# A change to a kernel

A Trainium2 kernel in raw Bass. Each change is traced through the code before it is run; then its result is given, and at the end why.

## The inputs

The reference program's inputs, by name, type and shape:

~~~text
x: float32 [64, 128, 256]
ctx_1024: float32 [64, 128, 256]
L0_xattn_W_q: float32 [256, 256]
L0_xattn_b_q: float32 [256]
L0_xattn_W_k: float32 [256, 256]
L0_xattn_b_k: float32 [256]
L0_xattn_W_v: float32 [256, 256]
L0_xattn_b_v: float32 [256]
L0_xattn_W_out: float32 [256, 256]
L0_xattn_b_out: float32 [256]
L0_ffn_W1: float32 [8, 256, 1024]
L0_ffn_b1: float32 [8, 1024]
L0_ffn_W2: float32 [8, 512, 256]
L0_ffn_b2: float32 [8, 256]
L0_ffn_Wr: float32 [256, 8]
L0_ffn_br: float32 [8]
~~~

## The kernel

This version passes the check below. Parts that the changes do not touch are left out, as marked.

~~~python
from contextlib import ExitStack
import concourse.bass as bass
from concourse import mybir
F32 = mybir.dt.float32
F32R = mybir.dt.float32r
BF16 = mybir.dt.bfloat16
I32 = mybir.dt.int32
U32 = mybir.dt.uint32
ALU = mybir.AluOpType
ACT = mybir.ActivationFunctionType
AX_X = mybir.AxisListType.X
P = 128
D = 256
KC = D // P
H = 16
DH = D // H
E = 8
TOPK = 2
F = 512
FC = F // P
EPS = 1e-5
SCALE = DH ** -0.5
GB = 4
LB = 8
HC = 4
NCH = H // HC
ROW = 272
TOK, GATE = D, D + 1
EB = 2 * P
ET = EB // P
C_ID, C_TRI, C_ONE, C_I8, C_BASE, C_THR, C_BLK, C_T8, C_P, C_PAR, C_END = 0, 128, 256, 384, 392, 400, 464, 608, 672, 673, 675
C_BQ, C_BK, C_BV, C_WR, C_ALL = 675, 677, 679, 681, 700
DT = 32
LG, RK = D, D + 32
def sizes(NB):
    T = NB * P
    REG = T + EB
    NBLK = (T * TOPK + E * (EB - 1)) // EB
    return T, REG, NBLK
def moe_layer(nc, x, ctxT, wqT, wkT, wvT, woT, bo, w1, b1, w2, b2, br, cst, out):
    NB = x.shape[0]
    T, REG, NBLK = sizes(NB)
    NI = NB // LB
    assert NB % LB == 0 and NI >= 3
    xs = nc.dram_tensor("routed_rows", (E * REG + EB, ROW), F32, kind="Internal").ap()
    outer = ExitStack()
    with outer:
        def sem(name):
            return outer.enter_context(nc.semaphore(name))
        bank = [outer.enter_context(nc.psum_tensor(f"bank{i}", [P, 512], F32)) for i in range(8)]
        consts = outer.enter_context(nc.sbuf_tensor("consts", [P, C_ALL], F32))
        cm = outer.enter_context(nc.sbuf_tensor("routed_before", [P, GB + 1, E], BF16))
        ones_bf = outer.enter_context(nc.sbuf_tensor("ones_bf", [P, P], BF16))
# ... lines 54 to 59 left out
def attention(nc, sem, bank, consts, ident, ones_bf, cm, s_const, s_carry, NB, NI, REG, xs,
              x, ctxT, wqT, wkT, wvT, woT, bo, br, cst, out):
    def real(t):
        return 0 <= t < NB
    def count(t, per=1, done=None):
        return t * per + (per if done is None else done)
    def groups(t, per=1):
        return (t // GB + 1) * per
    def pairs(t, per=1):
        return (t // 2 + 1) * per
    with ExitStack() as ctx:
        def sb(name, shape, dt):
            return ctx.enter_context(nc.sbuf_tensor(name, shape, dt))
        w_in = sb("w_in", [P, 4, KC, D], F32)
# ... lines 74 to 76 left out
        bob = sb("bo_rows", [P, D], F32)
# ... lines 78 to 87 left out
        st1 = sb("ln1_stats", [P, 2, 6], F32)
# ... lines 89 to 104 left out
        ct = sb("ctx_by_token", [P, NCH, P // DT, DT], F32)
# ... lines 106 to 136 left out
        tokf = sb("token_f", [P, LB], F32)
        s_w = sem("weights_loaded"); s_wh = sem("weights_hi"); s_wl = sem("weights_lo"); s_set = sem("setup_done"); s_bvr = sem("bv_columns"); s_wn = [sem(f"weight{n}_loaded") for n in range(4)]; s_bvo = sem("bv_projected"); s_bo = sem("bo_complete"); s_bke = sem("bk_masked")
        s_ldx = [sem(f"x_loaded{i}") for i in range(LB)]
        s_ldc = [sem(f"ctx_loaded{i}") for i in range(2)]; s_chi = sem("ctx_hi_part"); s_clo = sem("ctx_lo_part")
        s_ldr = [sem(f"xres_loaded{i}") for i in range(2)]
        s_st1 = sem("ln1_stats_done"); s_pr1 = sem("ln1_rstd_parts"); s_pr2 = sem("ln2_rstd_parts"); s_mv1 = sem("ln1_mv_done"); s_ve1 = sem("ln1_ve_done")
        s_rs1 = sem("ln1_rstd_done"); s_xn = sem("ln1_done")
        s_xT = sem("xT_done"); s_xh = sem("xT_hi_done"); s_xl = sem("xT_lo_done")
        s_qk = sem("qk_proj_done"); s_ev = sem("qk_copied")
        s_vm = sem("v_proj_done"); s_v = sem("v_done")
        s_s = sem("scores_done"); s_mx = sem("max_done"); s_nmh = sem("max_hi_done"); s_nm = sem("minus_max_done")
        s_mt = sem("max_T_done"); s_mT = sem("max_T_copied"); s_mrow = [sem(f"max_rows_loaded{i}") for i in range(2)]
# ... lines 149 to 155 left out
        s_top = sem("top_vals_done"); s_ix = sem("top_idx_done"); s_ixf = sem("top_idx_f_done"); s_oh = sem("onehot_done")
        s_mask = sem("mask_done"); s_gd = sem("gate_diff_done"); s_ge = sem("gate_exp_done")
        s_gden = sem("gate_den_done"); s_g1 = sem("gate1_done"); s_g2 = sem("gate2_done"); s_gg = sem("gates_oh_done")
        s_rk = sem("rank_done"); s_tp = sem("rank_read"); s_dsel = sem("dest_sel_done"); s_dstf = sem("dest_f_done")
        s_route = sem("routing_done"); s_zero = sem("v_zeroed"); s_zro = sem("zeros_set"); s_ones = sem("ones_set"); s_sc = sem("rows_scattered"); s_free = sem("row_buffers_free")
        block = ctx.enter_context(nc.Block())
        def run(before, slot):
            before()
            for t in range(NB + GB + 2):
                slot(t)
        @block.sync
        def _(sp):
            def load_x(t):
                if real(t - LB):
                    sp.wait_ge(s_xn, count(t - LB))
                sp.dma_start(x_in[:, t % LB, :], x[t]).then_inc(s_ldx[t % LB], 16)
            def load_c(g):
                if g >= 2:
                    sp.wait_ge(s_clo, KC * (g - 1))
                sp.dma_start(c_in[:, g % 2], ctxT[g]).then_inc(s_ldc[g % 2], 16)
            def before():
                for t in range(2):
                    load_x(t)
                sp.dma_start(consts[:], cst).then_inc(s_const, 16)
                for t in range(2, 4):
                    load_x(t)
                load_c(0)
                for t in range(4, LB):
                    load_x(t)
                load_c(1)
                for dst, b in ((bob, bo), (brb, br)):
                    sp.dma_start(dst[:], b.rearrange("(o n) -> o n", o=1).to_broadcast([P, b.shape[0]])).then_inc(s_w, 16)
                for t in range(LB, LB + 6):
                    load_x(t)
                load_c(2)
            def slot(t):
                if real(t - 3):
                    sp.wait_ge(s_x2, count(t - 3))
                    sp.dma_start(out[(t - 3) * P:(t - 2) * P, :], x2[:, (t - 3) % 2, :]).then_inc(s_x2d[(t - 3) % 2], 16)
                if real(t - 1):
                    if real(t - 3):
                        sp.wait_ge(s_xb, count(t - 3))
                    sp.dma_start(xres[:, (t - 1) % 2, :], x[t - 1]).then_inc(s_ldr[(t - 1) % 2], 16)
                if real(t + 14):
                    load_x(t + 14)
                if t % GB == 0 and real(t + 3 * GB):
                    load_c(t // GB + 3)
                if real(t):
                    sp.wait_ge(s_mT, count(t))
                    for part in range(2):
                        sp.dma_start(nmr[part:part + 97:32, t % 2, :],
                                     nmT[H * part:H * (part + 1), t % 2, :]).then_inc(s_mrow[t % 2], 16)
# ... lines 208 to 211 left out
        def _(pe):
            mm = nc.tensor.matmul
            def split3(dst, a_hi, a_lo, b_hi, b_lo):
                n = len(a_hi)
                for c in range(n):
                    mm(dst, a_hi[c], b_hi[c], start=(c == 0), stop=False)
                    mm(dst, a_hi[c], b_lo[c], start=False, stop=False)
                    last = mm(dst, a_lo[c], b_hi[c], start=False, stop=(c == n - 1))
                return last
            def to_T(t, bk):
                pe.wait_ge(s_xn, count(t))
                for c in range(KC):
                    last = nc.tensor.transpose(bk[:, c * P:(c + 1) * P], xn[:, t % LB, c * P:(c + 1) * P], ident)
                last.then_inc(s_xT, 1)
            def qk_proj(g, o, bk):
                par = g % 2
                if o == 0:
                    pe.wait_ge(s_xl, GB * (g + 1))
                if o == 2:
                    pe.wait_ge(s_clo, KC * (g + 1))
                w, c0, src = (0 if o < 2 else 1), (o % 2) * P, (0 if o < 2 else KC)
                split3(bk[:, :],
                       [w_hi[:, w, c, c0:c0 + P] for c in range(KC)], [w_lo[:, w, c, c0:c0 + P] for c in range(KC)],
                       [t_hi[:, par, src + c, :] for c in range(KC)], [t_lo[:, par, src + c, :] for c in range(KC)]
                       ).then_inc(s_qk, 1)
            def v_proj(t, bk):
                q, par = t % GB, (t // GB) % 2
                pe.wait_ge(s_clo, KC * (t // GB + 1))
                sl = slice(q * P, (q + 1) * P)
                split3(bk[:, 0:D],
                       [t_hi[:, par, KC + c, sl] for c in range(KC)], [t_lo[:, par, KC + c, sl] for c in range(KC)],
                       [w_hi[:, 2, c, :] for c in range(KC)], [w_lo[:, 2, c, :] for c in range(KC)]
                       ).then_inc(s_vm, 1)
            def scores(t):
                g, par, sl = t // GB, (t // GB) % 2, slice((t % GB) * P, (t % GB + 1) * P)
                q_T = (qT0[:, g % 3, sl], qT1[:, g % 2, sl])
                if t % GB == 0:
                    pe.wait_ge(s_ev, GB * (t // GB + 1))
                if real(t - 2):
                    pe.wait_ge(s_exp, count(t - 2, NCH))
                for c in range(KC):
                    for b in range(NCH):
                        rows = slice(32 * b, 32 * (b + 1))
                        last = mm(bank[b][:, c * 2 * P:(c + 1) * 2 * P].rearrange("p (e n) -> p e n", e=2),
                                  q_T[c][rows, :], kT[rows, par, c, :, sl], start=True, stop=True)
                        if c == KC - 1:
                            last.then_inc(s_s, 1)
            def scores_T(t):
                g, par, sl = t // GB, (t // GB) % 2, slice((t % GB) * P, (t % GB + 1) * P)
                q_T = (qT0[:, g % 3, sl], qT1[:, g % 2, sl])
                pe.wait_ge(s_mrow[t % 2], pairs(t, 32))
                if real(t + 1):
                    pe.wait_ge(s_mx, count(t + 1, NCH))
                else:
                    pe.wait_ge(s_exp, count(t - 1, NCH))
                for b in range(NCH):
                    mm(bank[b][:, :], ones_bf[32 * b:32 * b + 2, :], nmr[32 * b:32 * b + 2, t % 2, :], start=True, stop=False)
                for r in range(HC):
                    c, e = r // 2, r % 2
                    for b in range(NCH):
                        rows = slice(32 * b, 32 * (b + 1))
                        last = mm(bank[b][:, r * P:(r + 1) * P], kT[rows, par, c, e, sl], q_T[c][rows, :],
                                  start=False, stop=(r == HC - 1))
                        if r == HC - 1:
                            last.then_inc(s_st, 1)
            def pv(t, b):
                pe.wait_ge(s_exp, count(t, NCH, b + 1))
                if b == 0:
                    pe.wait_ge(s_v, count(t))
                    if real(t - 1):
                        pe.wait_ge(s_ct, count(t - 1))
                    if real(t - 3):
                        pe.wait_ge(s_lgt, count(t - 3))
                    if t % GB == 0 and real(t - 8):
                        pe.wait_ge(s_tp, groups(t - 8))
                for r in range(HC):
                    last = mm(bank[4][32 * r:32 * r + 32, b * P:(b + 1) * P], va[:, t % LB, HC * b + r, :],
                              pT[:, b, r * P:(r + 1) * P], start=True, stop=True)
                last.then_inc(s_pv, 1)
            def before():
                pe.wait_ge(s_const, 16)
                for q in range(GB):
                    to_T(q, bank[q])
                pe.wait_ge(s_wl, 2)
                for o in range(4):
                    qk_proj(0, o, bank[4 + o])
                for q in range(GB):
                    pe.wait_ge(s_xl, q + 1)
                    to_T(GB + q, bank[q])
                pe.wait_ge(s_wl, 4)
                for q in range(GB):
                    pe.wait_ge(s_ev, q + 1)
                    v_proj(q, bank[4 + q])
                pe.wait_ge(s_bvr, 1)
                pe.wait_ge(s_v, 2)
                for c in range(KC):
                    last = mm(bank[5][:, 0:D], ct[:, c].rearrange("p t m -> p (t m)"), w_in[:, 3, c, :],
                              start=(c == 0), stop=(c == KC - 1))
                last.then_inc(s_bvo, 1)
                pe.wait_ge(s_set, 1)
                pe.wait_ge(s_ones, 1)
                pe.wait_ge(s_v, GB)
                pe.wait_ge(s_xl, LB)
                to_T(LB, bank[6])
            def slot(t):
                q, g = t % GB, t // GB + 1
                if real(t):
                    scores(t)
                if real(GB * g):
                    if real(t - 1):
                        pe.wait_ge(s_mT, count(t - 1))
                    else:
                        pe.wait_ge(s_bo, 1)
                    qk_proj(g, q, bank[5])
                if real(t - 4):
                    pe.wait_ge(s_n2, count(t - 4))
                    pe.wait_ge(s_ct, min(t - 1, NB))
                    if not real(t - 2):
                        pe.wait_ge(s_lgt, count(t - 5))
                        if q == 2 and real(t - 10):
                            pe.wait_ge(s_tp, groups(t - 10))
                    for c in range(KC):
                        last = nc.tensor.transpose(bank[4][:, c * P:(c + 1) * P],
                                                   xr[:, (t - 4) % LB, c * P:(c + 1) * P], ident)
                    last.then_inc(s_t3, 1)
                if real(t - 3):
                    pe.wait_ge(s_cl, count(t - 3))
                    pe.wait_ge(s_v, min(t + 4, NB))
                    split3(bank[7][:, 0:D], [ch[:, c, :] for c in range(KC)], [cl[:, c, :] for c in range(KC)],
                           [w_hi[:, 3, c, :] for c in range(KC)], [w_lo[:, 3, c, :] for c in range(KC)]
                           ).then_inc(s_out, 1)
                if q == 1 and real(t - 9):
                    pe.wait_ge(s_carry, groups(t - 9, GB + 1))
                    pe.wait_ge(s_ct, min(t - 1, NB))
                    if real(t - 4):
                        pe.wait_ge(s_nT, count(t - 4))
                    mm(bank[4][:, RK:RK + GB * E], tri_bf[:], mask[:].rearrange("p b e -> p (b e)"), start=True, stop=False)
                    mm(bank[4][:, RK:RK + GB * E], ones_bf[:], cm[:, 0:GB, :].rearrange("p b e -> p (b e)"),
                       start=False, stop=True).then_inc(s_rk, 1)
                if real(t - 4):
                    pe.wait_ge(s_nT, count(t - 4))
                    for c in range(KC):
                        last = mm(bank[4][:, LG:LG + E], nT[:, c, :], wrs[:, c, :], start=(c == 0), stop=(c == KC - 1))
                    last.then_inc(s_lg, 1)
                if real(t - 1):
                    scores_T(t - 1)
                if real(t + 4):
                    if real(t - 3):
                        pe.wait_ge(s_x2, count(t - 3))
                    else:
                        pe.wait_ge(s_v, t + 4)
                    v_proj(t + 4, bank[7])
                if real(t):
# ... lines 365 to 371 left out
                if real(t + 9):
                    pe.wait_ge(s_xl, t + 9)
                    to_T(t + 9, bank[6])
                if real(t - 1):
# ... lines 376 to 379 left out
        def _(act):
            def xT_hi(t, bk):
                q, par = t % GB, (t // GB) % 2
                act.wait_ge(s_xT, count(t))
                if q == 0 and real(t - LB):
                    act.wait_ge(s_qk, GB * (t // GB - 1))
                nc.scalar.activation(t_hi[:, par, 0:KC, q * P:(q + 1) * P],
                                     bk[:, 0:D].rearrange("p (c n) -> p c n", c=KC), ACT.Copy).then_inc(s_xh, 1)
            def ctx_hi(g, c):
                act.wait_ge(s_ldc[g % 2], (g // 2 + 1) * 16)
                act.wait_ge(s_vm, GB * (g - 1))
                nc.scalar.activation(t_hi[:, g % 2, KC + c, :], c_in[:, g % 2, c, :], ACT.Copy).then_inc(s_chi, 1)
# ... lines 392 to 406 left out
            def v_rows(t, bk):
                act.wait_ge(s_vm, count(t))
                if real(t - LB):
                    act.wait_ge(s_pv, count(t - LB, NCH))
                nc.scalar.activation(va[:, t % LB, :, 0:DH], bk[:, 0:D].rearrange("p (h d) -> p h d", h=H),
                                     ACT.Copy).then_inc(s_v, 1)
            def ln1_norm(t):
                k, h = (t // 2) % 2, t % 2
                act.wait_ge(s_rs1, pairs(t))
                if real(t - LB):
                    act.wait_ge(s_xT, count(t - LB))
                nc.scalar.activation(xn[:, t % LB, :], x_in[:, t % LB, :], ACT.Identity,
                                     bias=nb1[:, k, h:h + 1], scale=rs1[:, k, h:h + 1]).then_inc(s_xn, 1)
            def exps(t, b):
                act.wait_ge(s_st, count(t, NCH, b + 1))
                if real(t - 1):
                    act.wait_ge(s_pv, count(t - 1, NCH, b + 1))
                nc.scalar.activation(pT[:, b, :], bank[b][:, :], ACT.Exp, scale=SCALE).then_inc(s_exp, 1)
            def w_part_hi(n):
                act.wait_ge(s_wn[n], 16)
                nc.scalar.activation(w_hi[:, n], w_in[:, n], ACT.Copy).then_inc(s_wh, 1)
            def before():
                for n, w in enumerate((wqT, wkT, wvT, woT)):
                    act.dma_start(w_in[:, n], w.rearrange("(c p) n -> p c n", p=P)).then_inc(s_wn[n], 16)
                ln1_norm(0)
                ln1_norm(1)
                w_part_hi(0)
                ln1_norm(2)
                ln1_norm(3)
                w_part_hi(1)
                for q in range(GB):
                    xT_hi(q, bank[q])
                w_part_hi(2)
                ln1_norm(4)
                ln1_norm(5)
                w_part_hi(3)
                ln1_norm(6)
                ln1_norm(7)
                act.wait_ge(s_bke, 1)
                for o in range(4):
                    qk_out(0, o, bank[4 + o])
                for q in range(GB):
                    xT_hi(GB + q, bank[q])
                act.wait_ge(s_ones, 1)
                for q in range(GB):
                    v_rows(q, bank[4 + q])
                ln1_norm(LB)
                xT_hi(LB, bank[6])
                ln1_norm(LB + 1)
                act.wait_ge(s_chi, 2 * KC)
            def slot(t):
                q, g = t % GB, t // GB + 1
                if real(t - 4):
                    act.wait_ge(s_rs2, count(t - 4))
                    if real(t - 4 - LB):
                        act.wait_ge(s_free, count(t - 4 - LB))
                    nc.scalar.activation(xr[:, (t - 4) % LB, 0:D], x2[:, t % 2, :], ACT.Identity,
                                         bias=nb2[:, t % 2:t % 2 + 1], scale=rs2[:, t % 2:t % 2 + 1]).then_inc(s_n2, 1)
                if real(t - 4):
                    act.wait_ge(s_t3, count(t - 4))
                    if real(t - 5):
                        act.wait_ge(s_lg, count(t - 5))
                    nc.scalar.activation(nT[:].rearrange("p c n -> p (c n)"), bank[4][:, 0:D], ACT.Copy).then_inc(s_nT, 1)
                if real(GB * g):
                    qk_out(g, q, bank[5])
                if q == 0 and real(t - 8):
                    act.wait_ge(s_gd, groups(t - 8))
                    nc.scalar.activation(ge[:], gd[:], ACT.Exp).then_inc(s_ge, 1)
                if real(t - 1):
                    for b in range(NCH):
                        exps(t - 1, b)
                if real(t):
                    act.wait_ge(s_mt, count(t))
                    if real(t - 2):
                        act.wait_ge(s_mrow[t % 2], pairs(t - 2, 32))
                    nc.scalar.activation(nmT[:, t % 2, :], bank[5][0:2 * H, 0:P // 2].bitcast(BF16),
                                         ACT.Copy).then_inc(s_mT, 1)
                if real(t - 2):
                    act.wait_ge(s_cT, count(t - 2))
                    if real(t - 3):
                        act.wait_ge(s_out, count(t - 3))
                    nc.scalar.activation(ch[:], cT[:], ACT.Copy).then_inc(s_ch, 1)
                if real(t + 4):
                    v_rows(t + 4, bank[7])
                if real(t + 9):
                    xT_hi(t + 9, bank[6])
                if q % 2 == 0 and real(GB * (g + 1)):
                    ctx_hi(g + 1, q // 2)
                if real(t + 10):
                    ln1_norm(t + 10)
            run(before, slot)
        @block.vector
        def _(dve):
            V = nc.vector
            def ln1_stats(t):
                n = pairs(t)
                for h in range(2):
                    dve.wait_ge(s_ldx[(t + h) % LB], (t // LB + 1) * 16)
                    V.bn_stats(st1[:, h, :], x_in[:, (t + h) % LB, :]).then_inc(s_st1, 1)
                dve.wait_ge(s_st1, 2 * n)
                if n > 1:
                    dve.wait_ge(s_rs1, n - 1)
                for h in range(2):
                    V.bn_aggr(mv1[:, h, :], st1[:, h, :]).then_inc(s_mv1, 1)
                dve.wait_ge(s_mv1, 2 * n)
                V.tensor_scalar(ve1[:], mv1[:, :, 1], EPS, None, ALU.add).then_inc(s_ve1, 1)
            def xT_lo(t, bk):
                q, par = t % GB, (t // GB) % 2
                dve.wait_ge(s_xh, count(t))
                V.tensor_tensor(t_lo[:, par, 0:KC, q * P:(q + 1) * P], bk[:, 0:D].rearrange("p (c n) -> p c n", c=KC),
                                t_hi[:, par, 0:KC, q * P:(q + 1) * P].bitcast(F32), ALU.subtract).then_inc(s_xl, 1)
            def maxima(t, b):
                dve.wait_ge(s_s, count(t, NCH, b + 1))
                V.tensor_reduce(mx[:, t % 2, HC * b:HC * (b + 1)], bank[b][:, :].rearrange("p (h k) -> p h k", h=HC),
                                AX_X, ALU.max).then_inc(s_mx, 1)
            def top2(t):
                n, b0 = groups(t), t % LB
                dve.wait_ge(s_lgt, count(t + GB - 1))
                for q in range(GB):
                    V.max(mx8[:, q, :], lg[:, b0 + q, :]).then_inc(s_top, 1)
                dve.wait_ge(s_top, n * GB)
                for q in range(GB):
                    V.max_index(ix8[:, q, :], mx8[:, q, :], lg[:, b0 + q, :]).then_inc(s_ix, 1)
                V.tensor_tensor(gd[:], mx8[:, :, 1], mx8[:, :, 0], ALU.subtract).then_inc(s_gd, 1)
            def onehots(t):
                n = groups(t)
                dve.wait_ge(s_ix, n * GB)
                V.tensor_copy(ixf[:], ix8[:, :, 0:TOPK]).then_inc(s_ixf, 1)
                dve.wait_ge(s_ixf, n)
                for k in range(TOPK):
                    last = V.tensor_tensor(oh[:, :, k, :], ixf[:, :, k:k + 1].to_broadcast([P, GB, E]),
                                           consts[:, C_I8:C_I8 + E].rearrange("p (o e) -> p o e", o=1).to_broadcast([P, GB, E]),
                                           ALU.is_equal)
                last.then_inc(s_oh, 1)
                dve.wait_ge(s_oh, n)
                V.tensor_tensor(mask[:], oh[:, :, 0, :], oh[:, :, 1, :], ALU.add).then_inc(s_mask, 1)
            def carry(t, q):
                if q == 0:
                    dve.wait_ge(s_mask, groups(t))
                    V.tensor_copy(cm[:, 0, :], cm[:, GB, :]).then_inc(s_carry, 1)
                dve.wait_ge(s_carry, groups(t, GB + 1) - (GB - q))
                V.tensor_tensor(cm[:, q + 1, :], cm[:, q, :], mask[:, q, :], ALU.add).then_inc(s_carry, 1)
            def gates(t, step):
                n = groups(t)
                if step == 0:
                    dve.wait_ge(s_ge, n)
                    V.tensor_scalar(gden[:], ge[:], 1.0, None, ALU.add).then_inc(s_gden, 1)
                if step == 1:
                    dve.wait_ge(s_gden, n)
# ... lines 556 to 564 left out
            def ranks(t):
                dve.wait_ge(s_rk, groups(t))
                V.tensor_tensor(tpos[:], bank[4][:, RK:RK + GB * E].rearrange("p (b e) -> p b e", b=GB),
                                consts[:, C_BASE:C_BASE + E].rearrange("p (o e) -> p o e", o=1).to_broadcast([P, GB, E]),
                                ALU.add).then_inc(s_tp, 1)
            def dests(t):
                n = groups(t)
                dve.wait_ge(s_tp, n)
                for k in range(TOPK):
                    V.tensor_tensor(dsel[:, :, k, :], oh[:, :, k, :], tpos[:], ALU.mult).then_inc(s_dsel, 1)
            def dest_sums(t):
                n = groups(t)
                dve.wait_ge(s_dsel, TOPK * n)
                V.tensor_reduce(dstf[:], dsel[:], AX_X, ALU.add).then_inc(s_dstf, 1)
            def row_ends(t):
                n = groups(t)
                b0, par = t % LB, (t // GB) % 2
                dve.wait_ge(s_dstf, n)
                if real(t - LB):
                    dve.wait_ge(s_free, count(t - LB + GB - 1))
                V.tensor_copy(dsti[:, par], dstf[:])
                dve.wait_ge(s_gg, TOPK * n)
                V.tensor_tensor(xr[:, b0:b0 + GB, GATE:GATE + E], gg[:, :, 0, :], gg[:, :, 1, :], ALU.add)
                V.tensor_copy(xr[:, b0:b0 + GB, TOK].bitcast(I32), tokf[:, b0:b0 + GB]).then_inc(s_route, 1)
                V.tensor_scalar(tokf[:, b0:b0 + GB], tokf[:, b0:b0 + GB], float(LB * P), None, ALU.add)
            def w_part_lo(n):
                dve.wait_ge(s_wh, n + 1)
                V.tensor_tensor(w_lo[:, n], w_in[:, n], w_hi[:, n].bitcast(F32), ALU.subtract).then_inc(s_wl, 1)
            def before():
                V.memset(mhalf[:], -0.5)
                V.memset(zero[:], 0.0).then_inc(s_zro, 1)
                V.memset(cm[:, GB, :], 0.0)
                V.memset(ones_bf[:], 1.0)
                V.memset(xr[:, :, GATE + E:ROW], 0.0)
                ln1_stats(0)
                ln1_stats(2)
                dve.wait_ge(s_const, 16)
                for c in range(KC):
                    last = V.tensor_tensor(bke[:, c, :], bkc[:, c:c + 1].to_broadcast([P, 2]),
                                           consts[:, C_PAR:C_PAR + 2], ALU.mult)
                last.then_inc(s_bke, 1)
                w_part_lo(0)
                w_part_lo(1)
                for q in range(GB):
                    xT_lo(q, bank[q])
                ln1_stats(4)
                w_part_lo(2)
                ln1_stats(6)
                w_part_lo(3)
                V.tensor_copy(tri_bf[:], consts[:, C_TRI:C_TRI + P])
                V.tensor_copy(id_bf[:], ident)
                for b in range(LB):
                    last = V.tensor_scalar(tokf[:, b:b + 1], consts[:, C_P:C_P + 1], float(P * b), None, ALU.add)
                last.then_inc(s_set, 1)
                for c in range(KC):
                    last = V.tensor_copy(ct[:, c].rearrange("p t m -> p (t m)"), bvc[:, c:c + 1].to_broadcast([P, P]))
                last.then_inc(s_bvr, 1)
                for q in range(GB):
                    xT_lo(GB + q, bank[q])
                ln1_stats(LB)
                ln1_stats(LB + 2)
                dve.wait_ge(s_w, 32)
                dve.wait_ge(s_bvo, 1)
                V.tensor_tensor(bob[:], bob[:], bank[5][:, 0:D], ALU.add).then_inc(s_bo, 1)
            def slot(t):
                q = t % GB
                if real(t - 2):
                    dve.wait_ge(s_pv, count(t - 2, NCH))
                    V.transpose(ct[:].rearrange("p b t m -> p (b t m)"), bank[4][:, :]).then_inc(s_ct, 1)
                if real(t):
                    for b in range(NCH):
                        maxima(t, b)
                    dve.wait_ge(s_mx, count(t, NCH))
                    if real(t - 1):
                        dve.wait_ge(s_mt, count(t - 1))
                    V.scalar_tensor_tensor(nm[:, 0, :], mx[:, t % 2, :], -1.0, zero[:], ALU.mult, ALU.add).then_inc(s_nmh, 1)
                if real(t - 2):
                    dve.wait_ge(s_ct, count(t - 2))
                    V.reciprocal(rs[:], ct[:, :, :, DH]).then_inc(s_rs, 1)
                if real(t):
                    dve.wait_ge(s_nmh, count(t))
                    V.scalar_tensor_tensor(nm[:, 1, :], mx[:, t % 2, :], -1.0, nm[:, 0, :], ALU.mult,
                                           ALU.subtract).then_inc(s_nm, 1)
                if real(t + 8):
                    xT_lo(t + 8, bank[6])
                u = t - 3
                if real(u):
                    dve.wait_ge(s_out, count(u))
                    dve.wait_ge(s_xb, count(u))
                    if real(u - 2):
                        dve.wait_ge(s_n2, count(u - 2))
                        dve.wait_ge(s_x2d[u % 2], pairs(u - 2, 16))
                    V.tensor_tensor(x2[:, u % 2, :], bank[7][:, 0:D], xrb[:, u % 2, :], ALU.add).then_inc(s_x2, 1)
                if real(t - 2):
                    dve.wait_ge(s_rs, count(t - 2))
                    for k in range(2):
                        last = V.tensor_tensor(cn[:, :, :, k, :].rearrange("p c t m -> p c t m"), ct[:, k:NCH:2, :, 0:DH],
                                               rs[:, k:NCH:2, :].rearrange("p c (t o) -> p c t o", o=1)
                                               .to_broadcast([P, KC, P // DT, DH]), ALU.mult)
                    last.then_inc(s_cn, 1)
                if real(u):
                    dve.wait_ge(s_x2, count(u))
                    V.bn_stats(st2[:], x2[:, u % 2, :]).then_inc(s_st2, 1)
                if real(t - 2):
                    dve.wait_ge(s_cn, count(t - 2))
# ... lines 670 to 672 left out
                if real(t - 4):
                    dve.wait_ge(s_lg, count(t - 4))
                    V.tensor_tensor(lg[:, (t - 4) % LB, :], bank[4][:, LG:LG + E], brb[:], ALU.add).then_inc(s_lgt, 1)
                if q == 1 and real(t - 9):
                    ranks(t - 9)
                if real(u):
                    dve.wait_ge(s_st2, count(u))
                    V.bn_aggr(mv2[:, u % 2, :], st2[:]).then_inc(s_mv2, 1)
                if q == 1 and real(t - 9):
                    dests(t - 9)
                    gates(t - 9, 2)
                if real(u):
                    dve.wait_ge(s_mv2, count(u))
                    if real(u - 1):
                        dve.wait_ge(s_rs2, count(u - 1))
                    V.tensor_scalar(ve2[:], mv2[:, u % 2, 1:2], EPS, None, ALU.add).then_inc(s_ve2, 1)
                if q == 1 and real(t - 9):
                    dest_sums(t - 9)
                    gates(t - 9, 3)
                    row_ends(t - 9)
                if q == 3 and real(t - 7):
                    top2(t - 7)
                if q == 0 and real(t - 8):
                    onehots(t - 8)
                    carry(t - 8, 0)
# ... lines 698 to 707 left out
        def _(pool):
            G = nc.gpsimd
            def rstd(s_ve, s_pr, s_done, n, ve, mean, half, minus, rstd, shift):
                pool.wait_ge(s_ve, n)
                G.tensor_tensor(minus, zero[:, 0:half], mean, ALU.subtract).then_inc(s_pr, 1)
                G.tensor_tensor(rstd, ve, mhalf[:, 0:half], ALU.pow).then_inc(s_pr, 1)
                pool.wait_ge(s_pr, 2 * n)
                G.tensor_tensor(shift, minus, rstd, ALU.mult).then_inc(s_done, 1)
            def rstd1(t):
                n, k = pairs(t), (t // 2) % 2
                if n > 2:
                    pool.wait_ge(s_xn, 2 * (n - 2))
                rstd(s_ve1, s_pr1, s_rs1, n, ve1[:], mv1[:, :, 0], 2, nm1[:], rs1[:, k], nb1[:, k])
            def ctx_lo(g, c):
                pool.wait_ge(s_chi, KC * g + c + 1)
                G.tensor_tensor(t_lo[:, g % 2, KC + c, :], c_in[:, g % 2, c, :], t_hi[:, g % 2, KC + c, :].bitcast(F32),
                                ALU.subtract).then_inc(s_clo, 1)
            def free_rows(t):
                pool.wait_ge(s_sc, count(t, 16 * TOPK))
                pool.sem_inc(s_free, 1)
            def scatter(t):
                for k in range(TOPK):
                    G.indirect_dma_start(out=xs[:, :],
                                         out_offset=bass.IndirectOffsetOnAxis(
                                             ap=dsti[:, (t // GB) % 2, t % GB, k:k + 1], axis=0),
                                         in_=xr[:, t % LB, :], in_offset=None).then_inc(s_sc, 16)
            def ctx_first(g):
                pool.wait_ge(s_ldc[g % 2], 16)
                for c in range(KC):
                    G.tensor_copy(t_hi[:, g, KC + c, :], c_in[:, g, c, :]).then_inc(s_chi, 1)
                for c in range(KC):
                    ctx_lo(g, c)
            def before():
                G.memset(va[:].rearrange("p b h d -> p (b h d)"), 0.0).then_inc(s_zero, 1)
                pool.wait_ge(s_zero, 1)
                G.memset(va[:, :, :, DH:DH + 1], 1.0).then_inc(s_ones, 1)
                pool.wait_ge(s_zro, 1)
                rstd1(0)
                rstd1(2)
                ctx_first(0)
                rstd1(4)
                rstd1(6)
                ctx_first(1)
                rstd1(8)
                rstd1(10)
                pool.wait_ge(s_bo, 1)
            def slot(t):
                q, g = t % GB, t // GB + 1
                if real(t - 2):
                    u = t - 2
                    pool.wait_ge(s_ldr[u % 2], pairs(u, 16))
                    if real(u - 2):
                        pool.wait_ge(s_x2, count(u - 2))
                    G.tensor_tensor(xrb[:, u % 2, :], xres[:, u % 2, :], bob[:], ALU.add).then_inc(s_xb, 1)
                if real(t - 11):
                    free_rows(t - 11)
                if real(t - 10):
                    pool.wait_ge(s_route, groups(t - 10))
                    scatter(t - 10)
                if q % 2 == 1 and real(GB * (g + 1)):
                    ctx_lo(g + 1, q // 2)
                if real(t - 3):
                    u, k = t - 3, (t - 3) % 2
                    if real(u - 2):
                        pool.wait_ge(s_n2, count(u - 2))
                    rstd(s_ve2, s_pr2, s_rs2, count(u), ve2[:], mv2[:, k, 0:1], 1, nm2[:, k:k + 1],
                         rs2[:, k:k + 1], nb2[:, k:k + 1])
                if real(t - 2):
                    pool.wait_ge(s_ch, count(t - 2))
                    if real(t - 3):
                        pool.wait_ge(s_out, count(t - 3))
                    G.tensor_tensor(cl[:], cT[:], ch[:].bitcast(F32), ALU.subtract).then_inc(s_cl, 1)
                if t % 2 == 1 and real(t + 11):
                    rstd1(t + 11)
                if t == NB + GB + 1:
                    pool.wait_ge(s_route, NB // GB)
                    for b in range(NB - GB, NB):
                        scatter(b)
            run(before, slot)
            pool.wait_ge(s_sc, 16 * TOPK * NB)
def experts(nc, sem, bank, consts, ident, ones_bf, cm, T, REG, NBLK, xs, w1, b1, w2, b2, out):
    U = 4
    NT = NBLK
    NI = -(-NT // U)
    NTH = T // EB
    HM = FC // 2
    with ExitStack() as ctx:
        def sb(name, shape, dt):
            return ctx.enter_context(nc.sbuf_tensor(name, shape, dt))
# ... lines 797 to 839 left out
        def turns(eng, first, slot, last):
            first()
            for u in range(U):
                slot(0, u)
            with eng.Fori(1, NI - 1) as i:
                for u in range(U):
                    slot(i, u)
            for u in range(NT - U * (NI - 1)):
                slot(NI - 1, u)
            last(NI - 1, NT - U * (NI - 1))
        def blk(i, u):
            return i * U + u
        def real(i, u):
            return not isinstance(i, int) or 0 <= i * U + u < NT
        def n(i, u, per=1, done=None):
            return i * (U * per) + (u * per + (per if done is None else done))
        def n2(i, u):
            return i * (U // 2 * 16) + (u // 2 + 1) * 16
        def idle_rows(eng, experts):
            for e in experts:
                r = eng.value_load(prow[0:1, e:e + 1], min_val=0, max_val=E * REG - EB)
                eng.dma_start(xs[bass.ds(r, EB), :].rearrange("(t p) c -> p t c", p=P), pad).then_inc(s_pd, 16)
        @block.sync
        def _(sp):
            def load_rows(i, u):
                r = sp.value_load(tab[0:1, 1, bass.ds(blk(i, u), 1)], min_val=0, max_val=E * REG)
                if real(i, u - 2):
                    sp.wait_ge(s_xT, n(i, u - 2))
                    sp.wait_ge(s_meta, n(i, u - 2))
                sp.dma_start(xb[:, u % 2], xs[bass.ds(r, EB), :].rearrange("(t p) c -> p t c", p=P)).then_inc(s_ld[u % 2], 16)
            def load_w1(i, u):
                e = sp.value_load(tab[0:1, 0, bass.ds(blk(i, u), 1)], min_val=0, max_val=E - 1)
                if real(i, u - 2):
                    sp.wait_ge(s_w1h, n(i, u - 2, KC))
                    sp.wait_ge(s_w1l, n(i, u - 2, KC))
                sp.dma_start(w1r[:, u % 2], w1.rearrange("e k n -> (e k) n")[bass.ds(e * D, D), :]
                             .rearrange("(c p) n -> p c n", p=P)).then_inc(s_w1[u % 2], 16)
# ... lines 877 to 890 left out
            def slot(i, u):
                if real(i, u + 2):
                    load_rows(i, u + 2)
                    load_w1(i, u + 2)
            turns(sp, first, slot, lambda i, u: None)
        @block.tensor
        def _(pe):
            mm = nc.tensor.matmul
            def first():
                mm(bank[0][:, 0:E], ones_bf[:], cm[:, GB, :], start=True, stop=True).then_inc(s_cnt, 1)
                pe.wait_ge(s_b1l, 16)
                nc.tensor.transpose(bank[5][:, 0:E * 2 * FC], b1r[:], ident[0:E * 2 * FC, 0:E * 2 * FC]).then_inc(s_b1t, 1)
                to_T(0, 0)
            def to_T(i, u):
                pe.wait_ge(s_ld[u % 2], n2(i, u))
                if real(i, u - 1):
                    pe.wait_ge(s_xl, n(i, u - 1))
                for c in range(KC):
                    for t in range(ET):
                        last = nc.tensor.transpose(bank[4][:, c * EB + t * P:c * EB + (t + 1) * P],
                                                   xb[:, u % 2, t, c * P:(c + 1) * P], ident)
                last.then_inc(s_xT, 1)
            def up(i, u, bk, half, side):
                k = u % 2
                for m in range(HM):
                    at = side * F + (HM * half + m) * P
                    dst = bk[:, m * EB:(m + 1) * EB]
                    for c in range(KC):
                        mm(dst, w1h[:, k, c, at:at + P], xh[:, k, c, :], start=(c == 0), stop=False)
                        mm(dst, w1h[:, k, c, at:at + P], xl[:, k, c, :], start=False, stop=False)
                        last = mm(dst, w1l[:, k, c, at:at + P], xh[:, k, c, :], start=False, stop=(c == KC - 1))
                return last
# ... lines 923 to 935 left out
            def expert(i, u):
                return pe.value_load(tab[0:1, 0, bass.ds(blk(i, u), 1)], min_val=0, max_val=E - 1)
            def slot(i, u):
                pe.wait_ge(s_xl, n(i, u))
                pe.wait_ge(s_w1l, n(i, u, KC))
                for half in range(2):
                    if real(i, u - 1):
                        pe.wait_ge(s_sa, n(i, u - 1, FC, HM * (half + 1)))
                    up(i, u, bank[2 * half], half, 0).then_inc(s_a, 1)
                    if real(i, u - 1):
                        pe.wait_ge(s_ac, n(i, u - 1, FC, HM * (half + 1)))
                    up(i, u, bank[2 * half + 1], half, 1).then_inc(s_g, 1)
                    if half == 0 and real(i, u + 1):
                        to_T(i, u + 1)
                if real(i, u - 1):
                    if isinstance(i, int) and blk(i, u) == 1:
                        pe.wait_ge(s_w2l, E)
                    down(i, u - 1, expert(i, u - 1))
            def last(i, u):
                down(i, u - 1, expert(i, u - 1))
# ... lines 956 to 958 left out
            def first():
                for e in range(E):
                    act.wait_ge(s_w2[e], 16)
                    nc.scalar.activation(w2h[:, e * FC * D:(e + 1) * FC * D], w2r[:, e, :], ACT.Copy).then_inc(s_w2h, 1)
                act.wait_ge(s_pad, 1)
                idle_rows(act, range(E // 2))
                act.dma_start(xs[E * REG:E * REG + EB, :].rearrange("(t p) c -> p t c", p=P), pad).then_inc(s_pd, 16)
                w1_hi(0, 0)
                x_hi(0, 0)
            def w1_hi(i, u):
                act.wait_ge(s_w1[u % 2], n2(i, u))
                if real(i, u - 2):
                    act.wait_ge(s_g, n(i, u - 2, 2))
                for c in range(KC):
                    nc.scalar.activation(w1h[:, u % 2, c, :], w1r[:, u % 2, c, :], ACT.Copy).then_inc(s_w1h, 1)
            def x_hi(i, u):
                act.wait_ge(s_xT, n(i, u))
                if real(i, u - 2):
                    act.wait_ge(s_g, n(i, u - 2, 2))
                nc.scalar.activation(xh[:, u % 2].rearrange("p c n -> p (c n)"), bank[4][:, :], ACT.Copy).then_inc(s_xh, 1)
            def silu(i, u, half):
                act.wait_ge(s_a, n(i, u, 2, half + 1))
                act.wait_ge(s_meta, n(i, u))
                for m in range(HM):
                    c = HM * half + m
                    if real(i, u - 1):
                        act.wait_ge(s_ac, n(i, u - 1, FC, c + 1))
                    nc.scalar.activation(sa[:, c, :], bank[2 * half][:, m * EB:(m + 1) * EB], ACT.Silu,
                                         bias=b1c[:, u % 2, c:c + 1]).then_inc(s_sa, 1)
            def gated_bias(i, u):
                if isinstance(i, int) and blk(i, u) == 0:
                    act.wait_ge(s_b2, 16)
                act.wait_ge(s_meta, n(i, u))
                e = act.value_load(tab[0:1, 0, bass.ds(blk(i, u), 1)], min_val=0, max_val=E - 1)
                if real(i, u - 2):
                    act.wait_ge(s_yg, n(i, u - 2, ET))
                for t in range(ET):
                    nc.scalar.activation(b2g[:, u % 2, t, :], b2r[:, bass.ds(e * D, D)], ACT.Copy,
                                         scale=gt[:, u % U, t:t + 1]).then_inc(s_bg, 1)
            def act_hi(i, u, half):
                act.wait_ge(s_ac, n(i, u, FC, HM * (half + 1)))
                if real(i, u - 2):
                    act.wait_ge(s_y, n(i, u - 2, ET))
                sl = slice(HM * half, HM * (half + 1))
                nc.scalar.activation(ah[:, u % 2, sl, :], ac[:, sl, :], ACT.Copy).then_inc(s_ah, 1)
            def slot(i, u):
                if real(i, u + 1):
                    w1_hi(i, u + 1)
                silu(i, u, 0)
                act_hi(i, u, 0)
                gated_bias(i, u)
                silu(i, u, 1)
                if real(i, u + 1):
                    x_hi(i, u + 1)
                act_hi(i, u, 1)
            turns(act, first, slot, lambda i, u: None)
        @block.vector
        def _(dve):
            V = nc.vector
# ... lines 1018 to 1020 left out
            def step(ins):
                steps[0] += 1
                ins.then_inc(s_t, 1)
                dve.wait_ge(s_t, steps[0])
# ... lines 1025 to 1054 left out
            def first():
                for e in range(E):
                    dve.wait_ge(s_w2h, e + 1)
                    sl = slice(e * FC * D, (e + 1) * FC * D)
                    V.tensor_tensor(w2l[:, sl], w2r[:, e, :], w2h[:, sl].bitcast(F32), ALU.subtract).then_inc(s_w2l, 1)
                w1_lo(0, 0)
                dve.wait_ge(s_b1, 1)
                meta(0, 0)
                x_lo(0, 0)
            def w1_lo(i, u):
                for c in range(KC):
                    dve.wait_ge(s_w1h, n(i, u, KC, c + 1))
                    V.tensor_tensor(w1l[:, u % 2, c, :], w1r[:, u % 2, c, :], w1h[:, u % 2, c, :].bitcast(F32),
                                    ALU.subtract).then_inc(s_w1l, 1)
            def meta(i, u):
                dve.wait_ge(s_ld[u % 2], n2(i, u))
                if real(i, u - U):
                    dve.wait_ge(s_add, n(i, u - U, 16 * ET))
                V.tensor_copy(tk[:, u % U, :], xb[:, u % 2, :, TOK].bitcast(I32))
                e = dve.value_load(tab[0:1, 0, bass.ds(blk(i, u), 1)], min_val=0, max_val=E - 1)
                for t in range(ET):
                    V.tensor_copy(gt[:, u % U, t:t + 1], xb[:, u % 2, t, bass.ds(e + GATE, 1)])
                V.tensor_copy(b1c[:, u % 2, :], b1T[:, bass.ds(e * (2 * FC), 2 * FC)]).then_inc(s_meta, 1)
            def x_lo(i, u):
                dve.wait_ge(s_xh, n(i, u))
                V.tensor_tensor(xl[:, u % 2].rearrange("p c n -> p (c n)"), bank[4][:, :],
                                xh[:, u % 2].rearrange("p c n -> p (c n)").bitcast(F32), ALU.subtract).then_inc(s_xl, 1)
            def mult(i, u, half):
                dve.wait_ge(s_g, n(i, u, 2, half + 1))
                if real(i, u - 1):
                    dve.wait_ge(s_ah, n(i, u - 1, 2, half + 1))
                for m in range(HM):
                    c = HM * half + m
                    dve.wait_ge(s_sa, n(i, u, FC, c + 1))
                    V.scalar_tensor_tensor(ac[:, c, :], bank[2 * half + 1][:, m * EB:(m + 1) * EB],
                                           b1c[:, u % 2, FC + c:FC + c + 1], sa[:, c, :], ALU.add, ALU.mult).then_inc(s_ac, 1)
            def act_lo(i, u, half):
                dve.wait_ge(s_ah, n(i, u, 2, half + 1))
                sl = slice(HM * half, HM * (half + 1))
                V.tensor_tensor(al[:, u % 2, sl, :], ac[:, sl, :], ah[:, u % 2, sl, :].bitcast(F32),
                                ALU.subtract).then_inc(s_al, 1)
            def gate(i, u):
                dve.wait_ge(s_meta, n(i, u))
                dve.wait_ge(s_bg, n(i, u, ET))
                if real(i, u - 2):
                    dve.wait_ge(s_add, n(i, u - 2, 16 * ET))
                for t in range(ET):
                    dve.wait_ge(s_y, n(i, u, ET, t + 1))
                    V.scalar_tensor_tensor(yg[:, u % 2, t, :], bank[6 + t][:, 0:D], gt[:, u % U, t:t + 1],
                                           b2g[:, u % 2, t, :], ALU.mult, ALU.add).then_inc(s_yg, 1)
            def slot(i, u):
                if real(i, u + 1):
                    w1_lo(i, u + 1)
                mult(i, u, 0)
                if real(i, u + 1):
                    meta(i, u + 1)
                act_lo(i, u, 0)
                mult(i, u, 1)
                if real(i, u + 1):
                    x_lo(i, u + 1)
                act_lo(i, u, 1)
                if real(i, u - 1):
                    gate(i, u - 1)
            turns(dve, first, slot, lambda i, u: gate(i, u - 1))
        @block.gpsimd
        def _(pool):
            def slot(i, u):
                for t in range(ET):
                    pool.wait_ge(s_yg, n(i, u, ET, t + 1))
                    if t == 0 and real(i, u - 1):
                        pool.wait_ge(s_add, n(i, u - 1, 16 * ET))
                    pool.sem_inc(s_turn, 1)
                    nc.gpsimd.indirect_dma_start(out=out[:, :],
                                                 out_offset=bass.IndirectOffsetOnAxis(ap=tk[:, u % U, t:t + 1], axis=0),
                                                 in_=yg[:, u % 2, t, :], in_offset=None, compute_op=ALU.add).then_inc(s_add, 16)
            turns(pool, lambda: None, slot, lambda i, u: None)
            pool.wait_ge(s_add, 16 * ET * NT)
_INS = ["x", "ctx_1024", "L0_xattn_W_q", "L0_xattn_W_k", "L0_xattn_W_v", "L0_xattn_W_out", "L0_xattn_b_out",
        "L0_ffn_W1", "L0_ffn_b1", "L0_ffn_W2", "L0_ffn_b2", "L0_ffn_br"]
_TRANSPOSED = ("L0_xattn_W_q", "L0_xattn_W_k", "L0_xattn_W_v", "L0_xattn_W_out")
def shape_constants(NB):
    import numpy as np
    T, REG, NBLK = sizes(NB)
# ... lines 1138 to 1152 left out
def kernel(**inputs):
# ... lines 1154 to 1158 left out
    NB = inputs["x"].shape[0]
# ... lines 1160 to 1171 left out
    for name, a in laid.items():
        arrays[f"in_{name}"] = a
        args.append(nc.dram_tensor(f"in_{name}", a.shape, mybir.dt.from_np(a.dtype), kind="ExternalInput").ap())
    args.append(nc.dram_tensor("out_rows", (NB * P + EB, D), F32, kind="ExternalOutput").ap())
# ... lines 1176 to 1179 left out
~~~

## The check

Each version is built for the chip and then run in the instruction-level simulator with its race detector on. The run must end, and the outputs must be finite and agree with the reference within bounds. A version can fail by a data race, a semaphore race, a deadlock, NaN or inf, wrong values, a read of memory that it has not written, or a refusal by the build. The simulator fills memory that was never written with NaN and refuses most reads of bytes that still belong to an earlier tile.

## Change 1, to the kernel above

~~~diff
--- before.py
+++ after.py
@@ -174,11 +174,9 @@
                     sp.wait_ge(s_clo, KC * (g - 1))
                 sp.dma_start(c_in[:, g % 2], ctxT[g]).then_inc(s_ldc[g % 2], 16)
             def before():
-                for t in range(2):
+                for t in range(4):
                     load_x(t)
                 sp.dma_start(consts[:], cst).then_inc(s_const, 16)
-                for t in range(2, 4):
-                    load_x(t)
                 load_c(0)
                 for t in range(4, LB):
                     load_x(t)
@@ -278,6 +276,8 @@
                 pe.wait_ge(s_exp, count(t, NCH, b + 1))
                 if b == 0:
                     pe.wait_ge(s_v, count(t))
+                    if t == 0:
+                        pe.wait_ge(s_bo, 1)
                     if real(t - 1):
                         pe.wait_ge(s_ct, count(t - 1))
                     if real(t - 3):
@@ -302,26 +302,24 @@
                 for q in range(GB):
                     pe.wait_ge(s_ev, q + 1)
                     v_proj(q, bank[4 + q])
-                pe.wait_ge(s_bvr, 1)
-                pe.wait_ge(s_v, 2)
-                for c in range(KC):
-                    last = mm(bank[5][:, 0:D], ct[:, c].rearrange("p t m -> p (t m)"), w_in[:, 3, c, :],
-                              start=(c == 0), stop=(c == KC - 1))
-                last.then_inc(s_bvo, 1)
-                pe.wait_ge(s_set, 1)
-                pe.wait_ge(s_ones, 1)
                 pe.wait_ge(s_v, GB)
                 pe.wait_ge(s_xl, LB)
-                to_T(LB, bank[6])
             def slot(t):
                 q, g = t % GB, t // GB + 1
                 if real(t):
                     scores(t)
+                if t == 0:
+                    to_T(LB, bank[6])
+                    pe.wait_ge(s_bvr, 1)
+                    for c in range(KC):
+                        last = mm(bank[4][:, 0:D], ct[:, c].rearrange("p t m -> p (t m)"), w_in[:, 3, c, :],
+                                  start=(c == 0), stop=(c == KC - 1))
+                    last.then_inc(s_bvo, 1)
+                    pe.wait_ge(s_set, 1)
+                    pe.wait_ge(s_ones, 1)
                 if real(GB * g):
                     if real(t - 1):
                         pe.wait_ge(s_mT, count(t - 1))
-                    else:
-                        pe.wait_ge(s_bo, 1)
                     qk_proj(g, q, bank[5])
                 if real(t - 4):
                     pe.wait_ge(s_n2, count(t - 4))
@@ -611,6 +609,7 @@
                 w_part_lo(2)
                 ln1_stats(6)
                 w_part_lo(3)
+                ln1_stats(LB)
                 V.tensor_copy(tri_bf[:], consts[:, C_TRI:C_TRI + P])
                 V.tensor_copy(id_bf[:], ident)
                 for b in range(LB):
@@ -621,11 +620,7 @@
                 last.then_inc(s_bvr, 1)
                 for q in range(GB):
                     xT_lo(GB + q, bank[q])
-                ln1_stats(LB)
                 ln1_stats(LB + 2)
-                dve.wait_ge(s_w, 32)
-                dve.wait_ge(s_bvo, 1)
-                V.tensor_tensor(bob[:], bob[:], bank[5][:, 0:D], ALU.add).then_inc(s_bo, 1)
             def slot(t):
                 q = t % GB
                 if real(t - 2):
@@ -645,6 +640,10 @@
                     dve.wait_ge(s_nmh, count(t))
                     V.scalar_tensor_tensor(nm[:, 1, :], mx[:, t % 2, :], -1.0, nm[:, 0, :], ALU.mult,
                                            ALU.subtract).then_inc(s_nm, 1)
+                if t == 0:
+                    dve.wait_ge(s_w, 32)
+                    dve.wait_ge(s_bvo, 1)
+                    V.tensor_tensor(bob[:], bob[:], bank[4][:, 0:D], ALU.add).then_inc(s_bo, 1)
                 if real(t + 8):
                     xT_lo(t + 8, bank[6])
                 u = t - 3
@@ -759,13 +758,13 @@
                     if real(u - 2):
                         pool.wait_ge(s_x2, count(u - 2))
                     G.tensor_tensor(xrb[:, u % 2, :], xres[:, u % 2, :], bob[:], ALU.add).then_inc(s_xb, 1)
+                if q % 2 == 1 and real(GB * (g + 1)):
+                    ctx_lo(g + 1, q // 2)
                 if real(t - 11):
                     free_rows(t - 11)
                 if real(t - 10):
                     pool.wait_ge(s_route, groups(t - 10))
                     scatter(t - 10)
-                if q % 2 == 1 and real(GB * (g + 1)):
-                    ctx_lo(g + 1, q // 2)
                 if real(t - 3):
                     u, k = t - 3, (t - 3) % 2
                     if real(u - 2):
~~~

### Trace

1. The hunks in order.
 - SP `before`: `load_x(2)` and `load_x(3)` go ahead of the `consts` DMA. Touches `s_ldx`, `s_const`.
 - PE `pv`: for t = 0, b = 0 a new `pe.wait_ge(s_bo, 1)`, guarding bank 4.
 - PE `before`: loses the bias projection into bank 5, its waits (`s_bvr`, `s_v` 2), the `s_set` and `s_ones` waits and `to_T(LB, bank[6])`.
 - PE `slot`: at t = 0 after `scores(0)`, these come back with bank 4, except the `s_v` 2 wait; `qk_proj(1, 0, bank[5])` loses its `s_bo` wait.
 - DVE `before`: `ln1_stats(LB)` moves ahead of `s_set`, `s_bvr` and the second `xT_lo` loop; the `bob` addition leaves.
 - DVE `slot`: at t = 0 the `bob` addition reads bank 4, after the second `nm` write.
 - Pool `slot`: `ctx_lo` moves ahead of `free_rows` and `scatter`.

2. SP loads. `load_x(t)` waits only `if real(t - LB)`, so tiles 0 to 3 wait for nothing and the `consts` DMA is still issued. Consumers of `consts` keep `pe.wait_ge(s_const, 16)` and `dve.wait_ge(s_const, 16)`. Each `s_ldx` index has its own semaphore, so counts are unchanged. Only time moves.

3. Bank 4 before the bias matmul. `qk_proj(0, 0, bank[4])` is followed by `pe.wait_ge(s_ev, q + 1)` and `v_proj(0, bank[4])`, which ACT evacuates in `v_rows(0, bank[4])`, incrementing `s_v`. Does PE overwrite it too early? `pe.wait_ge(s_v, GB)` remains in `before`, so all of banks 4 to 7 have been read out. The removed `s_v >= 2` is weaker. Closed.

4. Bank 4 after the bias matmul. DVE reads `bank[4][:, 0:D]` after `s_bvo` 1. The next printed PE writer of bank 4 is `pv(0, 0)`; the transposes of `xr` begin at t = 4, the logits at t = 4, ranks at t = 10 or later. `pv(0, 0)` now waits for `s_bo` 1, which the addition itself increments, and b = 1 to 3 follow on the same queue. The call sites of `pv` are left out, but the wait sits in `pv` itself. Matmul versus DVE read is therefore ordered in both directions.

5. Operands of the bias matmul. `ct` is filled by DVE, with `s_bvr` on the last copy; PE still waits for it. `w_in[:, 3]` arrives on `s_wn[3]`: PE waited for `s_wl` 4 in `before`, which needs `w_part_lo(3)`, hence `s_wh` 4, hence `s_wn[3]` 16. Later overwriting of `ct` is `V.transpose` in DVE slot 2; DVE has waited for `s_bvo` in slot 0. Both uses are ordered.

6. Bank 5 without `s_bo`. The last users before `qk_proj(1, 0, bank[5])` are `v_proj(1)` and `v_rows(1)`, covered by `s_v` 4. The bias no longer uses bank 5, so no reader is left there. The `s_xl` wait of 8 is met. Closed.

7. `scores(0)` now precedes the `s_set`, `s_ones` and `to_T(8)` lines. It writes banks 0 to 3, last read by `xT_hi(4..7)` and `xT_lo(4..7)`; `pe.wait_ge(s_xl, LB)` stays ahead of it, and each `s_xl` follows its `s_xh`. Its inputs `qT0`, `qT1`, `kT` come under `pe.wait_ge(s_ev, 4)`; `qk_out` is left out. It reads neither `id_bf`, `tri_bf` nor `ones_bf`. `s_set` and `s_ones` are still waited for before the rest of slot 0, including the left-out lines.

8. `to_T(8, bank[6])`: bank 6 is freed by `s_v` 4, and `s_xn` 9 covers `xn[:, 0]`. `ident` is under `s_const`. `to_T(9, bank[6])` keeps its `s_xl` 9 wait.

9. Can start-up deadlock? ACT's `before` contains `xT_hi(8)`, waiting for `s_xT` 9, now sent after `scores(0)`. `scores(0)` needs `s_ev` 4 from `qk_out(0, 0..3)`, earlier in ACT's `before`. `to_T(8)` needs `ln1_norm(8)`, just ahead of `xT_hi(8)` on ACT; it needs `s_rs1` 5 from `rstd1(8)`. No circle there.

10. Pool ends `before` on `pool.wait_ge(s_bo, 1)`, now satisfied only in DVE slot 0. Does anything before that addition need a later Pool instruction? DVE needs `s_s` 4 (PE `scores(0)`), `s_w` 32 (SP) and `s_bvo` (PE: `s_xn` 9, `s_bvr` 1). `s_xn` 9 needs `rstd1(8)`, ahead of Pool's wait; `rstd1(10)` needs `s_ve1` 6 from `ln1_stats(10)`, still in DVE's `before`, and `s_xn` 8 from `ln1_norm(7)`. Everything sits ahead of the wait. DVE's `xT_lo(8)` comes after the addition, and `s_bvo` does not need `s_xl` 9. Closed: no cycle.

11. `ln1_stats(8)` earlier. It has n = 5: it waits for `s_ldx[0]` and `s_ldx[1]` at 32, and `s_rs1` 4. `load_x(8)` and `load_x(9)` need `s_xn` 1 and 2. `s_rs1` 4 is `rstd1(6)`, which needs `s_ve1` 4 (`ln1_stats(6)`, two lines earlier) and `s_xn` 4 (`ln1_norm(2)`, `ln1_norm(3)`). None needs `s_bvr`, `s_set` or the later `xT_lo`. `mv1` and `ve1` are rewritten only after `s_rs1` 4, when Pool has read them; `st1` was read before the earlier `s_mv1` 8 wait. `ln1_stats(10)` then waits for `s_rs1` 5, from `rstd1(8)`, needing `s_xn` 6 from ACT, whose `ln1_norm(4)` and `ln1_norm(5)` precede `qk_out`. Order among stats calls is kept, so cumulative counts hold.

12. The `bob` addition: `s_w` 32 means both broadcast loads landed. `bob` is updated in place over identical elements, with one PSUM input. Pool first reads `bob` in slot 2, after its `s_bo` wait. `brb` is read by DVE from slot 4 on, after the same `s_w` wait.

13. Pool's `ctx_lo` ahead of `scatter`. In slot 1 it waits for `s_chi` 5, from ACT's `ctx_hi(2, 0)` at the end of slot 0; middle trip t = 13, `ctx_lo(5, 0)` waits for `s_chi` 11 from ACT slot 12. ACT slot 12 needs `s_rs2` 9 (Pool slot 11) and `s_free` 1 (`free_rows(0)`, Pool slot 11). Neither belongs to Pool slot 13, so no cycle arises. The last trip, t = NB - 5 (q = 3, g + 1 = NB/4 - 1), has the same offsets.

14. Is `t_lo[:, g % 2, KC + c]` free then? `ctx_hi(g, c)` waits for `s_vm` `GB * (g - 1)`, so every `v_proj` of group g - 2 is finished, and the `qk_proj` of that group went earlier on PE. `ctx_lo` waits for that `s_chi`, so it inherits the order; `free_rows` and `scatter` guarded nothing of it. `xr`, `dsti` and `s_sc` order is untouched.

15. Forecast. No fault was found. The riskiest new access is DVE's read of bank 4 in slot 0 against `pv(0, 0)`, closed by `if t == 0: pe.wait_ge(s_bo, 1)`; the riskiest wait is Pool's on `s_bo`, closed by step 10. Left-out parts of `slot` and `qk_out` keep some doubt. The version is expected to pass.

Verdict before the run: it passes the check (chance of passing: 88 in 100).

### Result

The version passed the check. It also gave the right result on a Trainium2 chip.

## Why change 1 passed

A near version failed with a data race:

~~~text
PsumBankConflict: PSUM bank conflict (core 0): PE WRITE(bank0) and the earlier Activation READ(bank0) both use PSUM bank 0, partitions 0-31, and nothing orders them: the earlier instruction is Activation instruction #27 and engine PE is only synchronized with Activation instructions through #26.
Prior Instruction I-6668 : ACT Activation wait:S[xT_done]>=5 out=[dt.float32r@t_hi_set+2048:[[4096, 128], [512, 2], [1, 128]]] in=[dt.float32@bank0_set:[[512, 128], [1, 256]], 0, 1, 0] func=ActivationFunctionType.Copy  update:S[xT_hi_done]++1
[cut]
~~~

From that version to this one:

~~~diff
--- before.py
+++ after.py
@@ -303,4 +303,6 @@
                     pe.wait_ge(s_ev, q + 1)
                     v_proj(q, bank[4 + q])
+                pe.wait_ge(s_v, GB)
+                pe.wait_ge(s_xl, LB)
             def slot(t):
                 q, g = t % GB, t // GB + 1
@@ -308,6 +310,4 @@
                     scores(t)
                 if t == 0:
-                    pe.wait_ge(s_v, GB)
-                    pe.wait_ge(s_xl, LB)
                     to_T(LB, bank[6])
                     pe.wait_ge(s_bvr, 1)
~~~

The place most easily broken is the first `scores(0)`, now the first slot work after the shortened PE `before`. It writes `bank[0]` to `bank[3]`, which `xT_hi(4..7)` and `xT_lo(4..7)` read. For t = 0 `scores` itself waits just for `s_ev` 4. ACT issues `qk_out(0, 0..3)` before `xT_hi(4, bank[0])`, so that wait does not cover the reads. `pe.wait_ge(s_xl, LB)` stays ahead of `scores(0)`: `s_xl` 8 follows `xT_lo(7)`, which waited for `s_xh` 8, so both engines have finished with the four banks.

The near version placed `s_v` and `s_xl` after `scores(t)`. Its message names the ACT read by `wait:S[xT_done]>=5` and `bank0_set`, that is `xT_hi(4, bank[0])`, instruction #27, with PE synchronized through #26 (likely the last `qk_out`). The PE write is likely the first matmul of `scores(0)`.

The deciding rule, in the message and the Trainium skill's PSUM page: two engines on one bank and 32-partition quadrant must be ordered. The new bank 4 use is held by `s_v` 4 before it and, in `pv(0, 0)`, `s_bo` 1 after it. Removing that `s_bo` wait was not run.

The trace in hindsight. The forecast was right, and step 7 decided it: it named banks 0 to 3, their last readers and the `s_xl` line whose displacement broke the near version. Step 15 instead ranked bank 4 against `pv(0, 0)` as the riskiest access.

Step 4 is false at "ranks at t = 10 or later": `q == 1 and real(t - 9)` first holds at t = 9. Step 13 is false at "The last trip, t = NB - 5": `real(GB * (g + 1))` with q = 3 last holds at t = NB - 9, where g + 1 = NB/4 - 1. Neither changes its conclusion.

Steps 4 and 7 rested partly on left-out `pv` call sites and `qk_out`; the pass settles those doubts for the simulator, and the correct chip result is one separate observation.

To carry over. When a matmul is moved ahead of start-up work, list the last reader on each engine of every PSUM bank it writes, and check that a wait covering those reads still stands before it.
